# A change to a kernel

A Trainium2 kernel in Tile for eight cores. Each change is traced through the code before it is run; then its result is given, and at the end why.

## The inputs

From the reference program:

~~~python
kernel_name = 'mk_conv_seq_d1_conv_nchw64_aabca4'
~~~

The reference program's inputs, by name, type and shape, before any split over the cores:

~~~text
x: bfloat16 [2, 64, 96, 96]
L0_conv_n1_g: bfloat16 [64]
L0_conv_n1_b: bfloat16 [64]
L0_conv_w3: bfloat16 [64, 1, 3, 3]
L0_conv_b3: bfloat16 [64]
L0_conv_w5: bfloat16 [64, 1, 5, 5]
L0_conv_b5: bfloat16 [64]
L0_conv_w7: bfloat16 [64, 1, 7, 7]
L0_conv_b7: bfloat16 [64]
L0_conv_gate_w: bfloat16 [64, 64]
L0_conv_gate_b: bfloat16 [64]
L0_conv_proj_w: bfloat16 [64, 64]
L0_conv_proj_b: bfloat16 [64]
L0_conv_n2_g: bfloat16 [64]
L0_conv_n2_b: bfloat16 [64]
L0_conv_q_w: bfloat16 [64, 64]
L0_conv_q_b: bfloat16 [64]
L0_conv_k_w: bfloat16 [64, 64]
L0_conv_k_b: bfloat16 [64]
L0_conv_v_w: bfloat16 [64, 64]
L0_conv_v_b: bfloat16 [64]
~~~

## The kernel

This version passes the check below.

~~~python
import numpy as np
import concourse.bass as bass
import concourse.tile as tile
from concourse import mybir
from concourse.kernels.custom_comms.mesh import tile_mesh_allgather_device
from concourse.libnrt import PhysicalAddress, get_dma_mask_from_physical
from concourse.masks import make_identity
from concourse.replica_groups import logical_to_physical_core_id
FP = mybir.dt.float32
BF = mybir.dt.bfloat16
ACT = mybir.ActivationFunctionType
ALU = mybir.AluOpType
POOL = mybir.EngineType.Pool
SP = mybir.EngineType.SP
EPS = 1e-5
SHIFT = 0.8
L_MIN, L_LO, L_HI = 1e-30, 1e-26, 1e34
NT = 2304
NK = 9216
ONES2 = float(np.array([0x3F803F80], np.uint32).view(np.float32)[0])
def input_shard_spec():
    ch = (("core_b", "hbm"), None, None, None)
    return {"x": ("core_a", ("core_b", "hbm"), None, None), "L0_conv_w3": ch, "L0_conv_w5": ch, "L0_conv_w7": ch}
def _ranks(arm):
    r = arm.logical % 8
    base = arm.logical - r
    phys = [logical_to_physical_core_id(base + t, arm.node_id_4) for t in range(8)]
    pas = [PhysicalAddress.from_phys(p) for p in phys]
    masks = [get_dma_mask_from_physical(int(arm) % 128, p) for p in phys]
    return r, pas, masks
class _InOrder:
    def __init__(self, tc, eng):
        self._tc, self._eng = tc, eng
    def __getattr__(self, name):
        call = getattr(self._eng, name)
        def ordered(*args, **kwargs):
            return self._tc.keep_in_program_order(call(*args, **kwargs))
        return ordered
def kernel(tc, ins, outs):
    nc = tc.nc
    out = outs[0]
    ve, se, ge, te, sy = (_InOrder(tc, e) for e in (nc.vector, nc.scalar, nc.gpsimd, nc.tensor, nc.sync))
    P = {k.replace("L0_conv_", ""): v for k, v in ins.items()}
    x = P["x"]
    with tc.tile_pool(name="const", bufs=1) as cp, tc.tile_pool(name="work", bufs=2) as wp, \
            tc.tile_pool(name="pp", bufs=3) as pp, \
            tc.tile_pool(name="ps", bufs=1, space=bass.MemoryType.PSUM) as ps:
        def s_tile():
            return ps.tile([128, 1536], FP, name="s", bufs=2)
        def misc(shape, dt=FP):
            return ps.tile(shape, dt, name="misc", bufs=1)
        def lane(shape, dt=FP):
            return ps.tile(shape, dt, name="acc", bufs=1)
        KT = cp.tile([128, NK], BF, name="KT")
        ST = cp.tile([128, 4, 2, 4], FP, name="ST")
        FA = cp.tile([1, 8, 1], FP, name="FA")
        ST1 = cp.tile([128, 4, 2], FP, name="ST1")
        F = [cp.tile([128, 4, 117 if k == 0 else 96], BF, name=f"F{k}") for k in range(3)]
        XR = cp.tile([128, 12, 96], BF, name="XR")
        R = cp.tile([128, 4, NT], BF, name="R")
        with tc.collective(replica_groups=[list(range(8))], shared_outs=[KT[:], ST[:], R[:], FA[:], ST1[:], XR[:]] + [f[:] for f in F], sems=14) as cc:
            WRM = cp.tile([128, 512], BF, name="WRM")
            ve.memset(WRM[:].bitcast(FP), 0.0)
            H = cp.tile([128, 15, 102], BF, name="H")
            ve.memset(H[:, 0:1, :].bitcast(FP), 0.0)
            ve.memset(H[:, 12:13, :].bitcast(FP), 0.0)
            ve.memset(H[:, 1:12, 0:3], 0.0)
            ve.memset(H[:, 1:12, 99:102], 0.0)
            W7 = cp.tile([16, 49], BF, name="W7")
            W5 = cp.tile([16, 25], BF, name="W5")
            W3 = cp.tile([16, 9], BF, name="W3")
            MB = cp.tile([64, 5, 64], BF, name="MB")
            sy.dma_start(out=W7[:], in_=P["w7"].rearrange("c o a b -> c (o a b)"))
            sy.dma_start(out=W5[:], in_=P["w5"].rearrange("c o a b -> c (o a b)"))
            sy.dma_start(out=W3[:], in_=P["w3"].rearrange("c o a b -> c (o a b)"))
            def load_rows(eng, r):
                lo = 5 + r if r < 3 else r - 3
                k = 1 if r < 3 else 0
                eng.dma_start(out=H[16 * r:16 * r + 16, k:k + 12, 3:99],
                              in_=x[0].rearrange("c (k r) w -> r c k w", r=8)[lo, :, :, :])
            VN = ["n1_g", "n1_b", "b3", "b5", "b7", "gate_b", "proj_b", "n2_g", "n2_b", "q_b", "v_b"]
            VR = cp.tile([len(VN), 128], BF, name="VR")
            def load_vector(eng, j):
                eng.dma_start(out=VR[j:j + 1, 0:64], in_=P[VN[j]].rearrange("(o c) -> o c", o=1))
            for r in range(4):
                load_rows(sy, r)
            for j, n in ((0, "gate_w"), (1, "proj_w")):
                sy.dma_start(out=MB[0:64, j, :], in_=P[n][:, :])
            for j in range(5, len(VN)):
                load_vector(sy, j)
            for j, n in ((2, "q_w"), (3, "k_w"), (4, "v_w")):
                sy.dma_start(out=MB[0:64, j, :], in_=P[n][:, :])
            for r in range(4, 8):
                load_rows(ge, r)
            ident = cp.tile([128, 128], BF, name="ident")
            make_identity(nc, ident[:])
            WP = cp.tile([16, 23, 7], BF, name="WP")
            ve.memset(WP[:], 0.0)
            SEL = cp.tile([16, 1152], BF, name="SEL")
            ve.memset(SEL[:].bitcast(FP), 0.0)
            ep = cp.tile([128, 2], FP, name="ep")
            ve.memset(ep[:, 0:1], 0.0)
            ve.memset(ep[:, 1:2], EPS)
            nhalf = cp.tile([128, 1], FP, name="nhalf")
            ve.memset(nhalf[:], -0.5)
            DM = cp.tile([128, 1], FP, name="DM")
            se.activation(DM[:], nhalf[:], ACT.Tanh)
            one = cp.tile([128, 2], FP, name="one")
            ve.memset(one[:, 0:1], ONES2)
            ve.memset(one[:, 1:2], 0.0)
            Q = cp.tile([128, NT], BF, name="Q")
            se.copy(Q[64:128, :].bitcast(FP), one[64:128, 1:2].to_broadcast([64, NT // 2]))
            se.copy(KT[64:128, :].bitcast(FP), one[64:128, 0:1].to_broadcast([64, NK // 2]))
            ve.tensor_copy(SEL[:].rearrange("c (r d) -> c r d", r=8)[:, :, 0:16], ident[0:16, 0:16].rearrange("c (u d) -> c u d", u=1).to_broadcast([16, 8, 16]))
            I16 = cp.tile([128, 16], BF, name="I16")
            with nc.allow_low_precision("one term is not zero"):
                ve.tensor_reduce(out=I16[:], in_=ident[:].rearrange("p (r d) -> p d r", r=8), axis=mybir.AxisListType.X, op=ALU.add)
            def warm(n, bank=lane):
                w = bank([128, 512])
                for _ in range(n):
                    te.matmul(w[:], WRM[:, 0:128], WRM[:], start=True, stop=True)
            warm(7)
            MK = cp.tile([128, 4, 13], BF, name="MK")
            ve.memset(MK[:], 0.0)
            ve.memset(MK[:, 0:3, 3:10], 1.0)
            ve.memset(MK[0:48, 0, 3:10], 0.0)
            ve.memset(MK[0:48, 3, 3:10], 1.0)
            BD = cp.tile([128, 2, 128], BF, name="BD")
            ve.memset(BD[:], 0.0)
            on1 = cp.tile([128, 128], FP, name="on1")
            ve.memset(on1[:], 1326.0 / (64 * 9216))
            on2 = cp.tile([128, 128], FP, name="on2")
            ve.memset(on2[:], 1.0 / (512 * 1152))
            EPV = cp.tile([128, 32], FP, name="EPV")
            ve.memset(EPV[:], 0.0)
            ve.memset(EPV[:, 4:5], EPS * 512 * 1152 / 128)
            GY = cp.tile([128, 128], BF, name="GY")
            ve.memset(GY[:].bitcast(FP), 0.0)
            QA = cp.tile([128, 768], BF, name="QA")
            ve.memset(QA[64:128, :].bitcast(FP), 0.0)
            cs = cp.tile([128, 128], BF, name="cs")
            ve.memset(cs[:].bitcast(FP), 0.0)
            WVA = cp.tile([128, 128], BF, name="WVA")
            ve.memset(WVA[:].bitcast(FP), 0.0)
            LM = cp.tile([128, 390], BF, name="LM")
            ge.memset(LM[:].bitcast(FP), 0.0)
            ge.memset(LM[0:1, 64:390:65], L_MIN)
            on5 = cp.tile([128, 128], BF, name="on5")
            ge.memset(on5[:], 1.0)
            on4 = cp.tile([128, 1], FP, name="on4")
            ve.memset(on4[:], 1.0)
            on3 = cp.tile([64, 1], BF, name="on3")
            ve.memset(on3[:], 1.0)
            w7v = WP[:, 7:14, :]
            ve.tensor_copy(w7v, W7[:].rearrange("p (a b) -> p a b", a=7))
            ve.tensor_tensor(out=w7v[:, 1:6, 1:6], in0=w7v[:, 1:6, 1:6], in1=W5[:].rearrange("p (a b) -> p a b", a=5), op=ALU.add)
            ve.tensor_tensor(out=w7v[:, 2:5, 2:5], in0=w7v[:, 2:5, 2:5], in1=W3[:].rearrange("p (a b) -> p a b", a=3), op=ALU.add)
            wx = misc([128, 16, 7])
            for r in range(8):
                te.matmul(wx[:], SEL[:, 128 * r:128 * r + 128], WP[:, r:r + 16, :], start=(r == 0), stop=(r == 7))
            warm(4)
            WX = cp.tile([128, 2, 7, 8], FP, name="WX")
            for j in range(2):
                ve.tensor_copy(WX[:, j, :, :], wx[:, 8 * j:8 * j + 8, :].rearrange("p e d -> p d e"))
            D = [cp.tile([128, 7, 128], BF, name=f"D{j}") for j in range(2)]
            def taps(eng, j, a, b):
                n = (b - a) * 8
                eng.tensor_tensor(
                    out=D[j][:, a:b, :].rearrange("p d (e c) -> p (d e) c", c=16),
                    in0=I16[:].rearrange("p (u c) -> p u c", u=1).to_broadcast([128, n, 16]),
                    in1=WX[:, j, a:b, :].rearrange("p d (e u) -> p (d e) u", u=1).to_broadcast([128, n, 16]),
                    op=ALU.mult)
            taps(ve, 0, 0, 3)
            taps(ge, 1, 4, 7)
            for j in range(5):
                load_vector(ge, j)
            taps(ve, 0, 3, 7)
            taps(ve, 1, 0, 4)
            def rstd(tot, tag):
                m = cp.tile([128, 8], FP, name="m" + tag)
                if len(tot.shape) > 2:
                    ve.tensor_reduce(out=m[:, 0:2], in_=tot, axis=mybir.AxisListType.XY, op=ALU.add)
                else:
                    ve.tensor_tensor(out=m[:, 0:2], in0=tot, in1=ep[:], op=ALU.add)
                ve.scalar_tensor_tensor(out=m[:, 3:4], in0=m[:, 0:1], scalar=m[:, 0:1], in1=m[:, 1:2], op0=ALU.mult, op1=ALU.subtract, reverse1=True)
                ge.tensor_tensor(out=m[:, 4:5], in0=m[:, 3:4], in1=nhalf[:], op=ALU.pow)
                return m
            def affine(m, g, b):
                ve.tensor_tensor(out=m[:, 5:6], in0=g, in1=m[:, 4:5], op=ALU.mult)
                ve.tensor_tensor(out=m[:, 6:7], in0=m[:, 0:1], in1=m[:, 5:6], op=ALU.mult)
                ve.tensor_tensor(out=m[:, 7:8], in0=b, in1=m[:, 6:7], op=ALU.subtract)
            GP = [s_tile(), s_tile()]
            CV = [GP[0][:, 0:384], GP[1][:, 0:384]]
            Hk = H[:].rearrange("p (t k) w -> p t k w", k=3)
            def conv(k, j, dxs=range(7)):
                cv = CV[k].rearrange("p (t w) -> p t w", w=96)
                i = k + j
                for dx in dxs:
                    te.matmul(cv, D[j][:, dx, :], Hk[:, i // 3:i // 3 + 4, i % 3, dx:dx + 96], start=(j == 0 and dx == 0), stop=(j == 1 and dx == 6))
            def drain(k):
                se.copy(FS[k][:, :, 0:96], CV[k].rearrange("p (t w) -> p t w", w=96))
            FS = [cp.tile([128, 4, 117 if k == 0 else 96], BF, name=f"FS{k}") for k in range(3)]
            def peers4(arm):
                r, pas, masks = _ranks(arm)
                g0 = r - r % 4
                def dst(ap, t, sem):
                    return bass.Dst(ap, rid=pas[t].rid, pnc=pas[t].pnc, write_sem=cc.sems[sem].sem)
                return r % 4, [(d, g0 + (r + d) % 4) for d in (1, 2, 3)], [g0 + t for t in range(4)], dst
            def exchange(k):
                for arm in tc.SwitchCoreId([POOL], n=256):
                    q, _, team, dst = peers4(arm)
                    pieces = []
                    for e in range(8):
                        pr, t2_ = divmod(7 - e, 2)
                        for t in range(4):
                            pieces.append(([FS[k][16 * e:16 * e + 16, t, :]], [dst(F[k][64 * t2_ + 16 * q:64 * t2_ + 16 * q + 16, pr, :], team[t], 10 + k)]))
                    cc.remote_dma_fused([bass.RemoteDMATransfer(dma_engine_mask=0xFFFF, pieces=pieces)])
            for arm in tc.SwitchCoreId([POOL], n=256):
                q, _, team, dst = peers4(arm)
                pieces = []
                for u in range(24):
                    for t in range(4):
                        k, r = divmod(24 * t + u + 3, 8)
                        h = 64 * (u % 2) + 16 * q
                        pieces.append(([H[16 * r:16 * r + 16, k, 3:99]], [dst(XR[h:h + 16, u // 2, :], team[t], 13)]))
                cc.remote_dma_fused([bass.RemoteDMATransfer(dma_engine_mask=0xFFFF, pieces=pieces)])
            conv(0, 0)
            bs = cp.tile([128, 3, 6], FP, name="bs")
            hf = H[:, 0:13, :].rearrange("p k w -> p (k w)")
            for b in range(3):
                ve.bn_stats(out=bs[:, b, :], in_=hf[:, 442 * b:442 * b + 442])
            mv = ST1[:, 0, :]
            ve.bn_aggr(out=mv, in_=bs[:])
            ve.scalar_tensor_tensor(out=mv[:, 1:2], in0=mv[:, 0:1], scalar=mv[:, 0:1], in1=mv[:, 1:2], op0=ALU.mult, op1=ALU.add)
            for arm in tc.SwitchCoreId([POOL], n=256):
                _, others, _, dst = peers4(arm)
                cc.remote_dma_fused([bass.RemoteDMATransfer(dma_engine_mask=0xFFFF, srcs=[mv], dsts=[dst(ST1[:, d, :], t, 9) for d, t in others])])
            smp = misc([128, 3, 7])
            for j in range(2):
                for dx in range(7):
                    te.matmul(smp[:], D[j][:, dx, :], MK[:, j:j + 3, dx:dx + 7], start=(j == 0 and dx == 0), stop=(j == 1 and dx == 6))
            fm = FS[0][:, :, 96:117].rearrange("p t (k w) -> p t k w", k=3)
            for k in range(3):
                se.copy(fm[:, :, k, :], smp[:, 1:2, :].to_broadcast([128, 4, 7]))
            se.copy(fm[:, 0, 0, :], smp[:, 0, :])
            se.copy(fm[:, 3, 2, :], smp[:, 2, :])
            conv(0, 1)
            drain(0)
            exchange(0)
            conv(1, 0)
            cc.wait_inc(cc.sems[9], 48, acquire=[ST1[:, 1:4, :]])
            ve.tensor_copy(VR[:, 64:128], VR[:, 0:64])
            s1 = cp.tile([128, 2], FP, name="s1")
            ve.tensor_reduce(out=s1[:], in_=ST1[:].rearrange("p d f -> p f d"), axis=mybir.AxisListType.X, op=ALU.add)
            tp = lane([64, 2, 64], BF)
            te.transpose(tp[:, 0, :], MB[:, 0, :], ident[0:64, 0:64])
            te.transpose(tp[:, 1, :], MB[:, 1, :], ident[0:64, 0:64])
            vt = misc([128, 16])
            t1, vp = vt[:, 0:2], vt[:, 8:14].bitcast(BF)[:, 0:len(VN)]
            te.transpose(vp, VR[:], ident[0:len(VN), 0:len(VN)])
            te.matmul(t1, on1[:], s1[:], start=True, stop=True)
            conv(1, 1)
            cv2 = lane([128, 384])
            CV.append(cv2[:])
            conv(2, 0)
            VB = cp.tile([128, len(VN)], BF, name="VB")
            ve.tensor_copy(VB[:], vp)
            V = cp.tile([128, len(VN)], FP, name="V")
            ve.tensor_copy(V[:], VB[:])
            vec = {n: V[:, j:j + 1] for j, n in enumerate(VN)}
            bf = {n: VB[0:64, j:j + 1] for j, n in enumerate(VN)}
            m1 = rstd(t1, "1")
            cb = cp.tile([128, 1], FP, name="cb")
            ve.tensor_tensor(out=cb[:], in0=vec["b3"], in1=vec["b5"], op=ALU.add)
            ve.tensor_tensor(out=cb[:], in0=cb[:], in1=vec["b7"], op=ALU.add)
            affine(m1, vec["n1_g"], vec["n1_b"])
            A1, B1 = m1[:, 5:6], m1[:, 7:8]
            for t in range(2):
                h = slice(64 * t, 64 * t + 64)
                se.copy(BD[h, 0, h], tp[:, 0, :])
                se.mul(BD[h, 1, h], tp[:, 1, :], 0.5)
            drain(1)
            exchange(1)
            hgb = cp.tile([128, 1], FP, name="hgb")
            ve.tensor_scalar(out=hgb[:], in0=vec["gate_b"], scalar1=0.5, scalar2=None, op0=ALU.mult)
            GB = cp.tile([64, 64], BF, name="GB")
            kb = cp.tile([64, 1], FP, name="kb")
            gq = cp.tile([64, 3], FP, name="gq")
            CH = [(0, 4), (4, 4), (8, 2), (10, 2)]
            X2 = cp.tile([128, 1152], BF, name="X2")
            bs2 = ST[:, 0, :, :]
            JK = cp.tile([128, 384], BF, name="JK")
            fb = [cp.tile([128, 384], BF, name=f"fb{k}") for k in range(4)]
            fg = [cp.tile([128, 384], BF, name=f"fg{k}") for k in range(4)]
            th = [cp.tile([128, 384], BF, name=f"th{k}") for k in range(4)]
            ownv = KT[0:64, 0:NT].rearrange("p (i s w) -> p s i w", s=2, w=96)
            SB = cp.tile([128, 4, 3, 7], FP, name="SB")
            SX = cp.tile([128, 8, 96], FP, name="SX")
            def conv_bias():
                ve.tensor_scalar(out=SB[:].rearrange("p i k w -> p i (k w)"), in0=F[0][:, :, 96:117], scalar1=B1, scalar2=cb[:], op0=ALU.mult, op1=ALU.add)
            def expand(k):
                e = SX[:, 4 * k - 4:4 * k, :]
                se.copy(e[:, :, 3:93], SB[:, :, k, 3:4].to_broadcast([128, 4, 90]))
                se.copy(e[:, :, 0:3], SB[:, :, k, 0:3])
                se.copy(e[:, :, 93:96], SB[:, :, k, 4:7])
            def conv_out(k):
                i0, n = CH[k]
                f = F[i0 // 4][:, i0 % 4:i0 % 4 + n, 0:96]
                o = fb[k][:, 0:96 * n].rearrange("p (i w) -> p i w", w=96)
                if k:
                    ve.scalar_tensor_tensor(out=o, in0=f, scalar=A1, in1=SX[:, i0 - 4:i0 - 4 + n, :], op0=ALU.mult, op1=ALU.add)
                    return
                sb = SB[:, :, 0, :]
                ve.scalar_tensor_tensor(out=o[:, :, 3:93], in0=f[:, :, 3:93], scalar=A1, in1=sb[:, :, 3:4].to_broadcast([128, n, 90]), op0=ALU.mult, op1=ALU.add)
                ve.scalar_tensor_tensor(out=o[:, :, 0:3], in0=f[:, :, 0:3], scalar=A1, in1=sb[:, :, 0:3], op0=ALU.mult, op1=ALU.add)
                ve.scalar_tensor_tensor(out=o[:, :, 93:96], in0=f[:, :, 93:96], scalar=A1, in1=sb[:, :, 4:7], op0=ALU.mult, op1=ALU.add)
            def gate(k):
                w = 96 * CH[k][1]
                y = GB_[k]
                te.matmul(y, BD[:, 0, :], fb[k][:, 0:w], start=True, stop=True)
                se.activation(th[k][:, 0:w], y, ACT.Tanh, bias=hgb[:], scale=0.5)
            def gated(k):
                w = 96 * CH[k][1]
                ve.tensor_tensor(out=fg[k][:, 0:w], in0=th[k][:, 0:w], in1=fb[k][:, 0:w], op=ALU.mult)
            def proj(k):
                i0, n = CH[k]
                w = 96 * n
                y = PB_[k]
                te.matmul(y, BD[:, 1, :], fb[k][:, 0:w], start=True, stop=False)
                te.matmul(y, BD[:, 1, :], fg[k][:, 0:w], start=False, stop=True)
            def residual(k):
                i0, n = CH[k]
                w = 96 * n
                y = PB_[k]
                xo = X2[:, 96 * i0:96 * (i0 + n)]
                ve.scalar_tensor_tensor(out=xo, in0=y, scalar=vec["proj_b"], in1=XR[:, i0:i0 + n, :].rearrange("p i w -> p (i w)"), op0=ALU.add, op1=ALU.add, accum_out=bs2[:, 0, k:k + 1])
            def stats(k):
                i0, n = CH[k]
                se.activation(JK[:, 0:96 * n], X2[:, 96 * i0:96 * (i0 + n)], ACT.Square, accum_out=bs2[:, 1, k:k + 1])
            def own(k):
                i0, n = CH[k]
                for s in range(2):
                    (se.copy if k == 3 else ge.tensor_copy)(ownv[:, s, i0:i0 + n, :], X2[64 * s:64 * s + 64, 96 * i0:96 * (i0 + n)].rearrange("p (i w) -> p i w", w=96))
            GB_ = [GP[0][:, 512:896], GP[1][:, 512:896]]
            PB_ = [GP[0][:, 1024:1408], GP[1][:, 1024:1408]]
            def arrived(k):
                cc.wait_inc(cc.sems[10 + k], 64, acquire=[F[k][:]])
            arrived(0)
            conv_bias()
            conv_out(0)
            WVT = cp.tile([64, 128], BF, name="WVT")
            wm = misc([64, 256])
            tv, gp = wm[:, 0:32].bitcast(BF), wm[:, 64:128]
            te.transpose(tv, MB[0:64, 4, :], ident[0:64, 0:64])
            te.matmul(gp, MB[0:64, 2, :], MB[0:64, 3, :], start=True, stop=True)
            expand(1)
            expand(2)
            conv(2, 1, range(3))
            gate(0)
            conv(2, 1, range(3, 7))
            arrived(1)
            conv_out(1)
            drain(2)
            exchange(2)
            gate(1)
            ve.tensor_copy(WVT[:, 0:64], tv)
            ve.tensor_copy(WVT[:, 64:128], tv)
            ve.tensor_copy(GB[:], gp)
            ve.tensor_scalar(out=GY[0:64, 0:64], in0=gp, scalar1=vec["n2_g"][0:64], scalar2=None, op0=ALU.mult)
            gated(0)
            proj(0)
            cc.wait_inc(cc.sems[13], 64, acquire=[XR[:]])
            residual(0)
            stats(0)
            gated(1)
            g2, p2 = misc([128, 192]), lane([128, 192])
            GB_ += [g2[:], GP[0][:, 0:192]]
            PB_ += [p2[:], GP[1][:, 0:192]]
            arrived(2)
            conv_out(2)
            proj(1)
            gate(2)
            conv_out(3)
            gate(3)
            own(0)
            residual(1)
            gated(2)
            gated(3)
            stats(1)
            own(1)
            VT = cp.tile([128, 72, 66], BF, name="VT")
            def transpose_values(b, j0=0, j1=9, t=None, copy=ve.tensor_copy):
                t = misc([128, 9, 66], BF) if t is None else t
                for j in range(j0, j1):
                    te.transpose(t[:, j, :], KT[0:66, (9 * b + j) * 128:(9 * b + j + 1) * 128], ident[0:66, 0:66])
                copy(VT[:, 9 * b + j0:9 * b + j1, :], t[:, j0:j1, :])
            GRP = [(0, 768), (768, 768), (1536, 512), (2048, 256)]
            proj(2)
            residual(2)
            stats(2)
            proj(3)
            residual(3)
            stats(3)
            wu = misc([64, 4])
            up, kp = wu[:, 0:2], wu[:, 2:3]
            te.matmul(kp, MB[0:64, 3, :], bf["q_b"], start=True, stop=True)
            te.matmul(up[:, 0:1], GB[:], bf["n2_b"], start=True, stop=True)
            te.matmul(up[:, 1:2], GY[0:64, 0:64], on3[:], start=True, stop=True)
            own(2)
            own(3)
            q0 = s_tile()
            yv = q0[:, 0:768]
            for a, n in ((0, 512), (512, 256)):
                te.matmul(yv[:, a:a + n], GY[:], KT[:, a:a + n], start=True, stop=True)
            ve.tensor_scalar(out=gq[:, 0:1], in0=vec["n2_g"][0:64], scalar1=0.125, scalar2=None, op0=ALU.mult)
            ve.tensor_copy(kb[:], kp)
            ve.scalar_tensor_tensor(out=gq[:, 1:2], in0=up[:, 0:1], scalar=kb[:], in1=gq[:, 0:1], op0=ALU.add, op1=ALU.mult)
            ve.tensor_tensor(out=gq[:, 2:3], in0=up[:, 1:2], in1=gq[:, 0:1], op=ALU.mult)
            for arm in tc.SwitchCoreId([POOL], n=256):
                r, pas, masks = _ranks(arm)
                g0 = r - r % 4
                peers = [(d, g0 + (r + d) % 4) for d in (1, 2, 3)]
                def dst(ap, t, sem):
                    return bass.Dst(ap, rid=pas[t].rid, pnc=pas[t].pnc, write_sem=sem.sem)
                cc.remote_dma_fused([bass.RemoteDMATransfer(
                    dma_engine_mask=0xFFFF, srcs=[bs2],
                    dsts=[dst(ST[:, d, :, :], t, cc.sems[0]) for d, t in peers])])
                for s in range(2):
                    cc.remote_dma_fused([bass.RemoteDMATransfer(
                        dma_engine_mask=0xFFFF, srcs=[X2[64 * s:64 * s + 64, :]],
                        dsts=[dst(KT[0:64, NT * d + 1152 * s:NT * d + 1152 * s + 1152], t, cc.sems[d]) for d, t in peers])])
            cc.wait_inc(cc.sems[0], 48, acquire=[ST[:, 1:4, :, :]])
            for d in (1, 2, 3):
                cc.wait_inc(cc.sems[d], 32, acquire=[KT[0:64, NT * d:NT * d + NT]])
            warm(4)
            t2 = lane([128, 4, 2, 4])
            te.matmul(t2[:].rearrange("p d f k -> p (d f k)"), on2[:], EPV[:], start=True, stop=False)
            te.matmul(t2[:].rearrange("p d f k -> p (d f k)"), on2[:], ST[:].rearrange("p d f k -> p (d f k)"), start=False, stop=True)
            m2 = rstd(t2[:].rearrange("p d f k -> p f d k"), "2")
            transpose_values(0, t=q0[:, 1024:1321].bitcast(BF).rearrange("p (j f) -> p j f", j=9), copy=se.copy)
            ya = misc([128, 256])
            te.matmul(ya[:], GY[:], KT[:, 0:256], start=True, stop=True)
            h64 = slice(0, 64)
            sA = cp.tile([64, 6], FP, name="sA")
            ve.reciprocal(sA[:, 4:5], m2[h64, 3:4])
            ve.tensor_tensor(out=sA[:, 0:1], in0=gq[:, 0:1], in1=sA[:, 4:5], op=ALU.mult)
            ve.scalar_tensor_tensor(out=sA[:, 5:6], in0=m2[h64, 0:1], scalar=sA[:, 4:5], in1=gq[:, 2:3], op0=ALU.mult, op1=ALU.mult)
            ve.scalar_tensor_tensor(out=sA[:, 1:2], in0=gq[:, 1:2], scalar=m2[h64, 4:5], in1=sA[:, 5:6], op0=ALU.mult, op1=ALU.subtract)
            ve.scalar_tensor_tensor(out=cs[0:64, 64:65], in0=m2[h64, 3:4], scalar=-SHIFT, in1=m2[h64, 4:5], op0=ALU.mult, op1=ALU.mult)
            mp, sf = [], []
            def first_q(k):
                a, b = 256 * k, 256 * k + 256
                ve.tensor_scalar(out=Q[0:64, a:b], in0=yv[0:64, a:b], scalar1=sA[:, 0:1], scalar2=sA[:, 1:2], op0=ALU.mult, op1=ALU.add)
            def first_shift(k):
                a, b = 256 * k, 256 * k + 256
                if k == 0:
                    se.activation(QA[0:64, a:b], ya[0:64, :], ACT.Abs, bias=sA[:, 1:2], scale=sA[:, 0:1])
                elif k == 1:
                    se.activation(QA[0:64, a:b], Q[0:64, a:b], ACT.Abs)
                else:
                    ve.scalar_tensor_tensor(out=QA[0:64, a:b], in0=Q[0:64, a:b], scalar=-1.0, in1=Q[0:64, a:b], op0=ALU.mult, op1=ALU.max)
                mp.append((misc if k == 1 else lane)([128, 256]))
                te.matmul(mp[k][:], cs[:], QA[:, a:b], start=True, stop=True)
            def first_row(k):
                (ve.tensor_copy if k else se.copy)(Q[64:65, 256 * k:256 * k + 256], mp[k][64:65])
            def bank(g, shape, dt=FP):
                return (lane if g % 2 == 0 else misc)(shape, dt)
            def queries(g, lo, n):
                qa = QA[:, 256 * (lo // 256 % 2):]
                def first():
                    y = bank(g + 1, [128, n])
                    te.matmul(y[:], GY[:], KT[:, lo:lo + n], start=True, stop=True)
                    ve.tensor_scalar(out=Q[0:64, lo:lo + n], in0=y[0:64, :], scalar1=sA[:, 0:1], scalar2=sA[:, 1:2], op0=ALU.mult, op1=ALU.add)
                    ve.scalar_tensor_tensor(out=qa[0:64, 0:n], in0=Q[0:64, lo:lo + n], scalar=-1.0, in1=Q[0:64, lo:lo + n], op0=ALU.mult, op1=ALU.max)
                def second():
                    mm = bank(g + 1, [128, n])
                    te.matmul(mm[:], cs[:], qa[:, 0:n], start=True, stop=True)
                    ve.tensor_copy(Q[64:65, lo:lo + n], mm[64:65, :])
                return [first, second]
            def value_weights():
                affine(m2, vec["n2_g"], vec["n2_b"])
                ve.tensor_copy(B2b[:], m2[h64, 7:8])
                for t in range(2):
                    h = slice(64 * t, 64 * t + 64)
                    ve.tensor_scalar(out=WVA[h, h], in0=WVT[:, 0:64], scalar1=m2[h64, 5:6], scalar2=None, op0=ALU.mult)
                bp = misc([128, 1])
                te.matmul(bp[:], WVT[:], B2b[:], start=True, stop=True)
                ve.tensor_tensor(out=bv[:], in0=bp[:], in1=vec["v_b"], op=ALU.add)
            B2b = cp.tile([64, 1], BF, name="B2b")
            bv = cp.tile([128, 1], FP, name="bv")
            LT = cp.tile([128, 18], FP, name="LT")
            steps = [(g, i) for g, (lo, n) in enumerate(GRP) for i in range(72 * n // 1536)]
            Pt, accs, done = {}, {}, {}
            POW = [3, 4, 2, 2]
            PZ = cp.tile([128, sum(POW), 128], BF, name="PZ")
            EU = cp.tile([128, 1], FP, name="EU")
            ge.memset(EU[:], float(np.e))
            def width(z):
                g, i = steps[z]
                return 1536 - (128 * POW[g] if z + 1 == len(steps) or steps[z + 1][0] != g else 0)
            def power(u, z):
                g = next(g for g in range(4) if u < sum(POW[:g + 1]))
                lo, n = GRP[g]
                c = lo + n - 128 * (sum(POW[:g + 1]) - u)
                y = bank(steps[z][0] + 1, [128, 128])
                te.matmul(y[:], KT[:, 71 * 128:72 * 128], Q[:, c:c + 128], start=True, stop=True)
                zs = wp.tile([128, 128], FP, name="zs")
                ve.tensor_copy(zs[:], y[:])
                ge.tensor_tensor(out=PZ[:, u, :], in0=EU[:].to_broadcast([128, 128]), in1=zs[:], op=ALU.pow)
            def first_scores():
                p = pp.tile([128, 1536], BF, name="p")
                s0 = s_tile()
                def busy(n):
                    for _ in range(n):
                        te.matmul(s0[:, 1024:1536], WRM[:, 0:128], WRM[:], start=True, stop=True)
                busy(3)
                for job, k in ((first_q, 0), (first_shift, 0), (first_q, 1), (first_row, 0), (first_shift, 1), (first_q, 2), (first_shift, 2), (first_row, 1), (first_row, 2)):
                    job(k)
                    if job == first_shift and k == 0:
                        busy(1)
                    if job == first_row:
                        s = (lambda: s0, lambda: misc([128, 512]), lambda: lane([128, 512]))[k]()
                        for jj in range(2):
                            te.matmul(s[:, 256 * jj:256 * jj + 256], KT[:, jj * 128:jj * 128 + 128], Q[:, 256 * k:256 * k + 256], start=True, stop=True)
                        sf.append(s)
                for k in range(3):
                    se.activation(p[:, 512 * k:512 * k + 512], sf[k][:, 0:512], ACT.Exp)
                Pt[0] = p
            def scores(z):
                g, i = steps[z]
                lo, n = GRP[g]
                s = s_tile()
                W = width(z)
                for jj in range(1536 // n):
                    blk = i * (1536 // n) + jj
                    a, b = jj * n, min((jj + 1) * n, W)
                    cuts = sorted({a, max(a, b)} | {c for c in (512, 1024) if a < c < b})
                    for a, b in zip(cuts, cuts[1:]):
                        te.matmul(s[:, a:b], KT[:, blk * 128:(blk + 1) * 128], Q[:, lo + a - jj * n:lo + b - jj * n], start=True, stop=True)
                p = pp.tile([128, 1536], BF, name="p")
                w = 768 if z == len(steps) - 1 else W
                for a in range(0, W, w):
                    b = min(a + w, W)
                    se.activation(p[:, a:b], s[:, a:b], ACT.Exp)
                Pt[z] = p
            def values(z):
                g, i = steps[z]
                lo, n = GRP[g]
                if i == 0:
                    accs[g] = bank(g, [128, n // 128, 65])
                    te.matmul(accs[g][:].rearrange("p t f -> p (t f)"), on5[:], LM[:, 0:65 * (n // 128)], start=True, stop=False, skip_group_check=True)
                p = Pt.pop(z)
                for jj in range(1536 // n):
                    blk = i * (1536 // n) + jj
                    for t in range(n // 128):
                        c = jj * n + t * 128 if z else 512 * (t // 2) + 256 * jj + 128 * (t % 2)
                        w = p[:, c:c + 128] if c < width(z) else PZ[:, sum(POW[:g + 1]) - (1536 - c) // 128, :]
                        te.matmul(accs[g][:, t, :], w, VT[:, blk, 0:65],
                                         start=False, stop=(blk == 71), skip_group_check=True)
            def normalise(g):
                lo, n = GRP[g]
                acc, T = accs[g], n // 128
                l = LT[:, lo // 128:lo // 128 + T]
                rl = wp.tile([128, 6], FP, name="rl")
                ve.reciprocal(rl[:, 0:T], acc[:, :, 64])
                o = wp.tile([128, 6, 64], BF, name="o")
                ve.tensor_tensor(out=o[:, 0:T, :], in0=acc[:, :, 0:64], in1=rl[:, 0:T].rearrange("p (t u) -> p t u", u=1).to_broadcast([128, T, 64]), op=ALU.mult)
                ve.tensor_copy(l, acc[:, :, 64])
                done[g] = o
            def project(g):
                lo, n = GRP[g]
                U = n // 256
                os_ = wp.tile([128, 384], BF, name="os")
                def turn(u0, u1):
                    ot = bank(g, [128, U, 128], BF)
                    for u in range(u0, u1):
                        te.transpose(ot[:, u, :], done[g][:, 2 * u:2 * u + 2, :].rearrange("p t f -> p (t f)"), ident[:])
                    ve.tensor_copy(os_[:, 128 * u0:128 * u1], ot[:, u0:u1, :].rearrange("p u f -> p (u f)"))
                def part():
                    pv = bank(g, [128, 128 * U])
                    te.matmul(pv[:], WVA[:], os_[:, 0:128 * U], start=True, stop=True)
                    for t in range(2):
                        h = slice(64 * t, 64 * t + 64)
                        r, x2 = (a[0:64, lo:lo + n].rearrange("c (u t f) -> t c u f", t=2, f=128)[t] for a in (R[:, 0, :], KT))
                        ve.scalar_tensor_tensor(out=r, in0=pv[h, :].rearrange("p (u f) -> p u f", f=128), scalar=bv[h, :], in1=x2, op0=ALU.add, op1=ALU.add)
                return [lambda u=u: turn(u, u + 1) for u in range(U)] + [part, lambda: send(g)]
            def send(g):
                lo, n = GRP[g]
                sl = slice(lo, lo + n)
                for arm in tc.SwitchCoreId([POOL, SP], n=256):
                    r, pas, masks = _ranks(arm)
                    if r == 0:
                        cc.wait_inc(cc.sems[4 + g], sum(16 if pas[t].phys // 4 == pas[0].phys // 4 else 8 for t in range(1, 8)), acquire=[R[:, :, sl]])
                        nc.sync.dma_start(out=out.rearrange("b c (q r) w -> (b c) q (r w)", q=4)[:, :, sl], in_=R[:, :, sl])
                    else:
                        cc.remote_dma_fused([bass.RemoteDMATransfer(
                            dma_engine_mask=masks[0], srcs=[R[0:64, 0, sl]],
                            dsts=[bass.Dst(R[64 * (r // 4):64 * (r // 4) + 64, r % 4, sl], rid=pas[0].rid, pnc=pas[0].pnc, write_sem=cc.sems[4 + g].sem)])])
            side = {}
            first = [z for z, (g, i) in enumerate(steps) if i == 0] + [len(steps)]
            def at(z, jobs, d=2):
                for k, job in enumerate(jobs):
                    side.setdefault(z + d * k, []).append(job)
            z = 0
            for b in range(1, 8):
                at(z, [lambda b=b: transpose_values(b, 0, 5), lambda b=b: transpose_values(b, 5, 9)])
                z += 4 if b < 3 else 3
            at(z, [value_weights])
            for k in range(4):
                at(z + 1 + 2 * k, queries(0, 768 + 192 * k, 192), 1)
            for k in range(2):
                at(first[1] + 18 + 4 * k, queries(1, 1536 + 256 * k, 256))
            at(first[1] + 27, queries(1, 2048, 256))
            for u in range(sum(POW)):
                z = 1 + 28 * u // 3
                at(z, [lambda u=u, z=z: power(u, z)])
            first_scores()
            scores(1)
            for z, (g, i) in enumerate(steps):
                if z + 2 < len(steps):
                    scores(z + 2)
                for job in side.get(z, []):
                    job()
                values(z)
                if z + 1 == len(steps):
                    normalise(g)
                    for job in project(g):
                        job()
                elif steps[z + 1][0] != g:
                    normalise(g)
                    at(z + 3, project(g), 2 if g < 2 else 1)
            GL = cp.tile([128, 18], FP, name="GL")
            gn = cp.tile([128, 1], FP, name="gn")
            ve.tensor_scalar(out=GL[:], in0=LT[:], scalar1=L_LO, scalar2=None, op0=ALU.is_ge)
            ve.scalar_tensor_tensor(out=GL[:], in0=LT[:], scalar=L_HI, in1=GL[:], op0=ALU.is_le, op1=ALU.mult, accum_out=gn[:])
            gc = lane([1, 1])
            te.matmul(gc[:], gn[:], on4[:], start=True, stop=True)
            FL = cp.tile([1, 1], FP, name="FL")
            ve.tensor_copy(FL[:], gc[:])
            cc.remote_dma_broadcast_einops(FA[:], FL[:], remote_sem=cc.sems[8], repeat="R p f -> S p R f")
            cc.wait_inc(cc.sems[8], 16, acquire=[FA[:]])
            fs = cp.tile([1, 1], FP, name="fs")
            ve.tensor_reduce(out=fs[:], in_=FA[:].rearrange("p r f -> p (r f)"), axis=mybir.AxisListType.X, op=ALU.add)
            BAD = cp.tile([1, 1], mybir.dt.int32, name="BAD")
            ve.tensor_scalar(out=BAD[:], in0=fs[:], scalar1=8.0 * NT, scalar2=None, op0=ALU.is_lt)
        bad = nc.values_load(BAD[0:1, 0:1], min_val=0, max_val=1)
        with tc.If(bad > 0, preferred_fallthrough_block=False):
            OT = cp.tile([64, NT], BF, name="OT")
            FR = cp.tile([64, 8, NT], BF, name="FR")
            with tc.For_i(0, NT, 128) as lo:
                q = wp.tile([128, 128], BF, name="fq")
                nc.vector.tensor_copy(q[:], Q[:, bass.ds(lo, 128)])
                mx = wp.tile([128, 8], FP, name="mx")
                nc.vector.memset(mx[:, 6:7], -3e38)
                with tc.For_i(0, NK, 1536) as k0:
                    s = s_tile()
                    for b in range(0, 1536, 512):
                        nc.tensor.matmul(s[:, b:b + 512], q[0:64, :], KT[0:64, bass.ds(k0 + b, 512)], start=True, stop=True)
                    nc.vector.tensor_reduce(out=mx[:, 0:1], in_=s[:], axis=mybir.AxisListType.X, op=ALU.max)
                    nc.vector.tensor_tensor(out=mx[:, 6:7], in0=mx[:, 6:7], in1=mx[:, 0:1], op=ALU.max)
                nm = wp.tile([128, 1], BF, name="nm")
                nc.vector.tensor_scalar(out=nm[:], in0=mx[:, 6:7], scalar1=-1.0, scalar2=None, op0=ALU.mult)
                mr = misc([128, 128])
                nc.tensor.matmul(mr[64:65, :], nm[:], ident[:], start=True, stop=True)
                nc.vector.tensor_copy(q[64:65, :], mr[64:65, :])
                sm = wp.tile([128, 65], FP, name="sm")
                nc.vector.memset(sm[:], 0.0)
                with tc.For_i(0, 72, 6) as b0:
                    s = s_tile()
                    for j in range(6):
                        nc.tensor.matmul(s[:, 128 * j:128 * j + 128], KT[:, bass.ds(b0 * 128 + 128 * j, 128)], q[:], start=True, stop=True)
                    p = pp.tile([128, 1536], BF, name="p")
                    nc.scalar.activation(p[:, 0:768], s[:, 0:768], ACT.Exp)
                    acc = lane([128, 65])
                    for j in range(6):
                        nc.tensor.matmul(acc[:], p[:, 128 * j:128 * j + 128], VT[:, bass.ds(b0 + j, 1), 0:65].rearrange("p o f -> p (o f)"), start=(j == 0), stop=(j == 5))
                    nc.vector.tensor_tensor(out=sm[:], in0=sm[:], in1=acc[:], op=ALU.add)
                nc.vector.reciprocal(mx[:, 7:8], sm[:, 64:65])
                o = wp.tile([128, 64], BF, name="fo")
                nc.vector.tensor_scalar(out=o[:], in0=sm[:, 0:64], scalar1=mx[:, 7:8], scalar2=None, op0=ALU.mult)
                ot = misc([64, 128], BF)
                nc.tensor.transpose(ot[:], o[:], ident[:])
                os_ = wp.tile([64, 128], BF, name="fs")
                nc.vector.tensor_copy(os_[:], ot[:])
                pv = misc([64, 128])
                nc.tensor.matmul(pv[:], WVA[0:64, 0:64], os_[:], start=True, stop=True)
                nc.vector.scalar_tensor_tensor(out=OT[:, bass.ds(lo, 128)], in0=pv[:], scalar=bv[0:64, :], in1=KT[0:64, bass.ds(lo, 128)], op0=ALU.add, op1=ALU.add)
            tile_mesh_allgather_device(tc, FR[:], OT[:], "R p f -> S p R f", replica_groups=[list(range(8))])
            for b in range(2):
                nc.sync.dma_start(out=out[b].rearrange("c (q r) w -> c q (r w)", q=4), in_=FR[:, 4 * b:4 * b + 4, :])
~~~

## The check

Each version is built for the chip and then run in the instruction-level simulator with its race detector on. The run must end, and the outputs must be finite and agree with the reference within bounds. A version can fail by a data race, a semaphore race, a deadlock, NaN or inf, wrong values, a read of memory that it has not written, or a refusal by the build. The simulator fills memory that was never written with NaN and refuses most reads of bytes that still belong to an earlier tile. Tile gives a tile its slot at its first write; tiles of one tag take their slots in the order in which the code first writes them, while other ready work may be reordered; a deadlock over slots is found when the kernel is built.

## Change 1, to the kernel above

~~~diff
--- before.py
+++ after.py
@@ -491,22 +491,23 @@
             LT = cp.tile([128, 18], FP, name="LT")
             steps = [(g, i) for g, (lo, n) in enumerate(GRP) for i in range(72 * n // 1536)]
             Pt, accs, done = {}, {}, {}
-            POW = [3, 4, 2, 2]
-            PZ = cp.tile([128, sum(POW), 128], BF, name="PZ")
+            POW = [3, 4, 0, 4]
+            PZ = [cp.tile([128, 128 * max(u, 1)], BF, name=f"PZ{g}") for g, u in enumerate(POW)]
             EU = cp.tile([128, 1], FP, name="EU")
             ge.memset(EU[:], float(np.e))
             def width(z):
                 g, i = steps[z]
                 return 1536 - (128 * POW[g] if z + 1 == len(steps) or steps[z + 1][0] != g else 0)
-            def power(u, z):
-                g = next(g for g in range(4) if u < sum(POW[:g + 1]))
+            def power(g, z):
                 lo, n = GRP[g]
-                c = lo + n - 128 * (sum(POW[:g + 1]) - u)
-                y = bank(steps[z][0] + 1, [128, 128])
-                te.matmul(y[:], KT[:, 71 * 128:72 * 128], Q[:, c:c + 128], start=True, stop=True)
-                zs = wp.tile([128, 128], FP, name="zs")
-                ve.tensor_copy(zs[:], y[:])
-                ge.tensor_tensor(out=PZ[:, u, :], in0=EU[:].to_broadcast([128, 128]), in1=zs[:], op=ALU.pow)
+                w = 128 * POW[g]
+                y = bank(steps[z][0] + 1, [128, w])
+                for a in range(0, w, n):
+                    b = min(a + n, w)
+                    te.matmul(y[:, a:b], KT[:, (71 - (w - 1) // n + a // n) * 128:(72 - (w - 1) // n + a // n) * 128], Q[:, lo + n - (b - a):lo + n], start=True, stop=True)
+                zs = wp.tile([128, 512], FP, name="zs")
+                ve.tensor_copy(zs[:, 0:w], y[:])
+                ge.tensor_tensor(out=PZ[g][:], in0=EU[:].to_broadcast([128, w]), in1=zs[:, 0:w], op=ALU.pow)
             def first_scores():
                 p = pp.tile([128, 1536], BF, name="p")
                 s0 = s_tile()
@@ -554,7 +555,7 @@
                     blk = i * (1536 // n) + jj
                     for t in range(n // 128):
                         c = jj * n + t * 128 if z else 512 * (t // 2) + 256 * jj + 128 * (t % 2)
-                        w = p[:, c:c + 128] if c < width(z) else PZ[:, sum(POW[:g + 1]) - (1536 - c) // 128, :]
+                        w = p[:, c:c + 128] if c < width(z) else PZ[g][:, c - width(z):c - width(z) + 128]
                         te.matmul(accs[g][:, t, :], w, VT[:, blk, 0:65],
                                          start=False, stop=(blk == 71), skip_group_check=True)
             def normalise(g):
@@ -606,14 +607,13 @@
                 at(z, [lambda b=b: transpose_values(b, 0, 5), lambda b=b: transpose_values(b, 5, 9)])
                 z += 4 if b < 3 else 3
             at(z, [value_weights])
-            for k in range(4):
-                at(z + 1 + 2 * k, queries(0, 768 + 192 * k, 192), 1)
+            for k, (a, b) in enumerate([(3, 5), (7, 9), (12, 15), (18, 21)]):
+                at(a, queries(0, 768 + 192 * k, 192), b - a)
             for k in range(2):
                 at(first[1] + 18 + 4 * k, queries(1, 1536 + 256 * k, 256))
             at(first[1] + 27, queries(1, 2048, 256))
-            for u in range(sum(POW)):
-                z = 1 + 28 * u // 3
-                at(z, [lambda u=u, z=z: power(u, z)])
+            for g, z in ((0, 1), (1, 29), (3, 64)):
+                at(z, [lambda g=g, z=z: power(g, z)])
             first_scores()
             scores(1)
             for z, (g, i) in enumerate(steps):
~~~

### Trace

1. The diff, hunk by hunk.
 - `POW` goes from `[3, 4, 2, 2]` to `[3, 4, 0, 4]`. `PZ` becomes four tiles PZ0 to PZ3 with 384, 512, 128 and 512 BF columns.
 - `power` is now called per group and makes all of a group's columns in one call. It takes a `bank(...)` tile of `[128, w]`, a matmul per `n` columns, and tag `zs` widened to 512 FP.
 - `values` indexes `PZ[g][:, c - width(z)...]`.
 - The group 0 side jobs that build Q[768:1536] move to steps (3,5), (7,9), (12,15), (18,21).
 - `power` runs at steps 1, 29 and 64 for groups 0, 1 and 3.

2. Step table. `72 * n // 1536` gives 36, 36, 24 and 12 steps, so `first` is [0, 36, 72, 96, 108]. The group-last steps are z = 35, 71, 95, 107. `width` there is 1152, 1024, 1536 and 1024; all other steps have 1536. Group 2 never reaches the `PZ` arm, since c is at most 1408, so the unwritten PZ2 is never read.

3. Do `scores` and the new widths cut cleanly?
 - z=35: n=768. jj=0 covers 0..768 and jj=1 covers 768..1152, with cuts at 512 and 1024.
 - z=107: n=256. jj=0..3 fill 0..1024. For jj=4, a=1024 and b=min(1280,1024)=1024, so the set has one element and no matmul is issued; jj=5 has a=1280 and b=1024, where `max(a, b)` again collapses it.
 - The exponentials at z=107 go in pieces of 768: 0..768 and 768..1024. Every column that `values` takes from `p` is written.

4. Which block and query does each PZ column hold?
 - Group 0: w=384, `(w-1)//n`=0, block 71, Q[384:768]. The reader at z=35, jj=1 (block 71), t=3..5 takes c=1152, 1280, 1408 and PZ columns 0, 128, 256, which are queries 384, 512, 640. Match.
 - Group 1: w=512, block 71, Q[1024:1536]. The reader at z=71 has c=1024..1408, t=2..5, queries 768+256 onward. Match.
 - Group 3: w=512, n=256, `(511)//256`=1. Column 0 uses block 70 and column 256 uses block 71, each with Q[2048:2304]. The reader at z=107, i=11, jj=4 is block 70 and jj=5 is block 71. Match.

5. Banks and slots. The widest `y` is 512 fp32, exactly one 2 KiB bank; the Trainium skill's PSUM page limits one matmul output to that.
 - z=1: steps[1][0]=0, `bank(1)` is misc, while accs[0] sits in lane.
 - z=29: also group 0, so misc again.
 - z=64: group 1, `bank(2)` is lane, while accs[1] sits in misc. `project(0)` used lane from z=38 and has finished; accs[2] comes only at z=72.
 Each `y` is read only by the following `ve.tensor_copy`, so its slot frees. No cycle over slots arises.

6. Do the moved side jobs collide on misc? The value transposes run at 0,2,4,6,8,10,11,13,14,16,17,19,20,22 and `value_weights` at 23. The moved jobs fall at 3,5,7,9,12,15,18,21, all other steps. Each misc tile is created and drained inside one job. QA regions: lo=768 and 960 use column 256, 1152 uses 0, 1344 uses 256; `second` of each k precedes `first` of the next, so nothing is overwritten early. GY, KT, sA and cs are all complete before the loop.

7. The gpsimd operands stay in SBUF: EU, zs and PZ; PSUM is read by `ve` only. `zs` grows 3 KiB over two buffers and PZ about 0.25 KiB, which is small.

8. Who writes Q, all of rows 0..127, before each `power` reads it?
 - power(0) at z=1: `first_q` and `first_row` for k=0..2 ran in `first_scores`, covering Q[0:768] rows 0..64. Closed.
 - power(1) at z=29: k=1..3 of the group 0 jobs cover 960..1536; the last `second` is at z=21. Closed, and this explains the move.
 - power(3) at z=64: Q[2048:2304] comes from `at(first[1] + 27, queries(1, 2048, 256))`. first[1]=36, so the start is 63, and `at` defaults to d=2. `first` lands at 63 and `second` at 65.

9. Does anything bring `second` ahead of 64? `side.setdefault(z + d * k, [])` gives keys 63 and 65. The loop at z=64 runs only side[64], which holds `power(3, 64)`. So the matmuls over Q[:, 2048:2304] are recorded before `ve.tensor_copy(Q[64:65, lo:lo + n], mm[64:65, :])`. The later row write is ordered after this read as a write after read, so no race arises: the read definitely sees the older value.

10. What is the older value? `se.copy(Q[64:128, :].bitcast(FP), one[64:128, 1:2]...)` writes zero to those rows. The bytes are thus initialised and row 64 is 0. KT rows 64 and up hold ones, so row 64 of Q adds the shift to every score. PZ3 becomes exp(score) instead of exp(score + shift).

11. Consequence. For queries 2048..2303, blocks 0..69 go through `scores` in group 3 (first issued at z=94) with row 64 written, and carry the shift. Blocks 70 and 71 do not. Both add into accs[3], including the ones column that forms the denominator, so the shift no longer cancels. The shift is -0.8 times the std times the sum of |q| over 64 channels, roughly five standard deviations of a score, so 256 keys out of 9216 get a weight multiplied by exp of that.

12. Can the fallback rescue it? `L_HI` is 1e34 and GL tests only the range of the sum. A factor of order e to a few units or tens leaves the sum in range, so BAD stays 0 and `send(3)` delivers wrong rows. Only extreme scores would trip it, or make the pow infinite. The input scale is not printed, so a very small shift hidden by the residual remains possible.

13. Weighing: slots, banks, indices and the moved jobs close. The one certain fault on every schedule is group 3's `power` one step before its shift row is written. It reads initialised zeros, so the forecast is finite but wrong values in the last 256 positions of each core's share; infinity is a lesser possibility.

Verdict before the run: it gives wrong values (chance of passing: 8 in 100).

### Result

The version produced NaN or inf.

~~~text
concourse.bass_interp.WorkerFailure: Worker process crashed during simulation: 2 (exit code 1)
Worker 2 raised bass_rust.NonfiniteError: the PE array's copy of I-5710's weights has 1 nonfinite elements, 0.006103515625%
~~~

## Trying a fix

Steps 8 to 10 found it: `power(3, 64)` reads zeros in `Q[64:65, 2048:2304]`. The 0.006103515625% is 1 of 16384, one 128×128 weight block; likely an unshifted score in `PZ[3]` overflowed in the pow. The call has to follow `second` at step 65.

~~~diff
--- before.py
+++ after.py
@@ -613,5 +613,5 @@
                 at(first[1] + 18 + 4 * k, queries(1, 1536 + 256 * k, 256))
             at(first[1] + 27, queries(1, 2048, 256))
-            for g, z in ((0, 1), (1, 29), (3, 64)):
+            for g, z in ((0, 1), (1, 29), (3, 66)):
                 at(z, [lambda g=g, z=z: power(g, z)])
             first_scores()
~~~

At step 66 the row write of step 65 is already recorded, so the matmul waits for it and `PZ[3]` holds shifted exponentials. Step 66 is still in group 1, so `y` takes lane before accs[2] does at step 72, and `project(1)` starts only at 74. `PZ[3]` is read at step 107. The calls for groups 0 and 1 already follow their row writes. The remaining risk is another nonfinite source that the message does not distinguish. Chance of passing: 93 in 100.

The patched version passed the check.

The pass confirms that moving group 3's `power` call removes the nonfinite weight; the patched version was not run on a chip. The move changes no values but those of `PZ[3]` and what is made from them, and `PZ[3]` is itself a weight operand in `values`, so the element was in `PZ[3]`. The patch cures the fault and keeps the whole regrouping, giving up only two steps of the early placement; the calls at steps 1 and 29 need no change. Step 65 would also follow `second`, since `power` is appended after it, but no run tried that.

## Why change 1 failed

Program order fixes which value of Q a read gets: a write recorded later cannot feed an earlier read. The order comes from the keys of `side` and, within one key, from the order of the `at` calls. Before the change group 3's `power` calls stood at steps 85 and 94, well after the row write.

The code has a guard: the infinite weight times the ones column makes LT infinite. `L_HI` then rejects that query, `BAD` becomes 1, and every core recomputes from `Q[0:64]` with a true maximum (not run).

On a chip this input would likely take that slow fallback and come out right, so only the checker objects.

The trace in hindsight. Steps 8 to 10 found the real cause. The error is in step 12, repeated in step 13. Step 12 assumed a lost factor "of order e to a few units or tens" and ranked infinity as the lesser case, with no estimate of the unshifted score.

The printed constants spoke against that. `L_LO, L_HI` of 1e-26 and 1e34 admit sums from about e^-60 to e^78, and the `cs`/`QA` path exists to hold the exponent down. Without it, nothing in `power` bounds `EU` raised to `zs`. The check also rejects infinity on the way, before any output is compared, so an overflow is met ahead of wrong values.

Step 12 did allow that extreme scores trip the fallback, yet it took the wrong rows as delivered. Where LT becomes infinite, `is_le` gives 0 and forces the recomputation, so wrong values were not certain for such inputs. Where nothing overflows and the sum stays within `L_HI`, the wrong rows are delivered, as step 12 says.

To carry over. When a precomputed exponential is moved earlier, check that the row carrying its overflow shift is written before the new step, including the spacing between paired jobs; if it is not, the weights are wrong, and they are infinite where the unshifted exponent overflows.
